# A change to a kernel

A Trainium2 kernel in raw Bass. Each change is traced through the code before it is run; then its result is given, and at the end why.

## The inputs

From the reference program:

~~~python
kernel_name = 'mk_xattn_ffn_d1_seqx_r8_259e78'
~~~

The reference program's inputs, by name, type and shape:

~~~text
x: float32 [4, 512, 128]
ctx_1024: float32 [4, 32, 128]
L0_xattn_Wq: float32 [128, 128]
L0_xattn_Wkv: float32 [128, 256]
L0_xattn_Wout: float32 [128, 128]
L0_xattn_bout: float32 [128]
L0_ffn_slot_query: float32 [1, 16, 128]
L0_ffn_d_Wq: float32 [128, 128]
L0_ffn_d_Wk: float32 [128, 128]
L0_ffn_d_Wv: float32 [128, 128]
L0_ffn_d_Wo: float32 [128, 128]
L0_ffn_d_bq: float32 [128]
L0_ffn_d_bk: float32 [128]
L0_ffn_d_bv: float32 [128]
L0_ffn_d_bo: float32 [128]
L0_ffn_c_Wq: float32 [128, 128]
L0_ffn_c_Wk: float32 [128, 128]
L0_ffn_c_Wv: float32 [128, 128]
L0_ffn_c_Wo: float32 [128, 128]
L0_ffn_c_bq: float32 [128]
L0_ffn_c_bk: float32 [128]
L0_ffn_c_bv: float32 [128]
L0_ffn_c_bo: float32 [128]
L0_ffn_e_ln_g: float32 [16, 128]
L0_ffn_e_ln_b: float32 [16, 128]
L0_ffn_e_W1: float32 [16, 128, 512]
L0_ffn_e_b1: float32 [16, 512]
L0_ffn_e_Wg: float32 [16, 128, 512]
L0_ffn_e_bg: float32 [16, 512]
L0_ffn_e_W2: float32 [16, 512, 128]
L0_ffn_e_b2: float32 [16, 128]
~~~

## The kernel

This version passes the check below. Parts that the changes do not touch are left out, as marked.

~~~python
from contextlib import ExitStack
import concourse.bass as bass
from concourse import mybir
F32 = mybir.dt.float32
BF16 = mybir.dt.bfloat16
ALU = mybir.AluOpType
ACT = mybir.ActivationFunctionType
AX = mybir.AxisListType
P = 128
B = 4
T = 512
NT = T // P
D = 128
H = 16
DH = D // H
MEM = 32
KEYS = MEM + T
S = 16
# ... lines 19 to 21 left out
SCALE = DH ** -0.5
BIG = -1.0e30
HG = 4
NGB = H // HG
NGROUPS = B * NGB
LEAD = 2
TICKS = 14
UNITS = 11
Q_TERMS = [0, 0, 1, 1, 2, 0]
K_TERMS = [0, 1, 0, 1, 0, 2]
SHIFT_ROW = 2 * DH * len(Q_TERMS)
SLOTS = NGROUPS + 2
A_STATS, A_RSTD, A_NORM, A_T, A_Q, A_K, A_V, A_VM = 0, 2, 4, 7, 9, 13, 28, 30
A_END = A_VM + 3
# ... lines 36 to 41 left out
READ = 1
# ... lines 43 to 45 left out
    slot, tick = slot + tick // TICKS, tick % TICKS
# ... lines 47 to 49 left out
    slot, tick = slot + tick // TICKS, tick % TICKS
    at = slot - NGB - 1
    return (at // NGB, at % NGB * TICKS + tick) if at >= 0 and at // NGB < B - 1 else (None, -1)
PROJ_USES = {A_T: "xnT", A_Q: "q", A_K: "k", A_V: "v", A_VM: "vmem"}
def count_uses():
    first = ["ctxT", "kmem"] + [(0, n) for n in PROJ_USES.values()]
    second = []
    for slot in range(-LEAD, SLOTS):
# ... lines 58 to 74 left out
    one = {P_ATT: "att", P_OUT: "out", P_T: "xn2T", P_QC: "qc", P_KD: "kd", P_VD: "vd", P_SUM: "sum"}
    return [(b, one[n])] if n in one else []
# ... lines 77 to 82 stand in the diff
            return ctx.enter_context(nc.sbuf_tensor(name, shape, dt))
# ... lines 84 to 87 left out
        score_bank = [ps(f"score_bank{n}", [P, 512]) for n in range(3)]
        scoreT_bank = [ps(f"scoreT_bank{n}", [P, 512]) for n in range(2)]
        pv_bank = ps("pv_bank", [P, 512])
        area0 = ps("area0", [P, 512])
        area1 = ps("area1", [P, 512])
        x = sb("x", [P, B, NT, D])
        xn = sb("xn", [P, NT, D])
        xnT = sb("xnT", [P, T])
        ctx_in = sb("ctx_in", [P, D])
        ctxT = sb("ctxT", [P, B, HG, MEM])
        wq_cols = sb("wq_cols", [P, D])
        wk_cols = sb("wk_cols", [P, D])
# ... lines 100 to 103 left out
        cw = {n: sb(f"cw_{n}", [P, D]) for n in "qkvo"}
# ... lines 105 to 114 left out
        ident = sb("ident", [P, P])
# ... lines 116 to 120 left out
        zero_rows = sb("zero_rows", [4 * H // 2, T], BF16)
# ... lines 122 to 127 left out
        mhalf = sb("mhalf", [P, NT])
# ... lines 129 to 133 left out
        kp = sb("kp", [P, 3, KEYS], BF16)
        kmem = sb("kmem", [P, 3, B * MEM], BF16)
        res = sb("res", [P, T])
        resk = sb("resk", [P, T])
        q_stack = [sb(f"q_stack{n}", [P, H // 2, T], BF16) for n in range(2)]
# ... lines 139 to 165 left out
        k0 = k_stack[0][:, :, :].rearrange("p h n -> p (h n)").bitcast(F32)
        k1 = k_stack[1][:, :, :].rearrange("p h n -> p (h n)").bitcast(F32)
        q0 = q_stack[0][:, :, :].rearrange("p h n -> p (h n)").bitcast(F32)
# ... lines 169 to 176 left out
        b1_rows = oT[:, :, :]
        bg_rows = q1.rearrange("p (g n) -> p g n", g=NGB)
        hT = probs[0][:, 8, :].rearrange("p (e c) -> p e c", c=32)
        uvT = [probs[0][:, 9, :], probs[0][:, 10, :]]
        ub = [probs[1][:, 8, :], probs[1][:, 9, :]]
        gb = [probs[1][:, 10, :], res[:, :]]
        uv = [resk[:, :], qp[:, 0:2, :].rearrange("p a n -> p (a n)").bitcast(F32)]
        ysb = xn[:, :, :].rearrange("p t d -> p (t d)")
# ... lines 185 to 190 stand in the diff
        o_mv = sb("o_mv", [B * S, 2])
        h_rows = sb("h_rows", [B * S, D])
        o2T = sb("o2T", [P, B, S])
        kcT = sb("kcT", [P, B, S])
        vcT = sb("vcT", [P, B, S])
# ... lines 196 to 202 stand in the diff
        names = ("x_in0 x_in1 attn_w_in ctx_in_sem slot_w_in late_w_in bout_in rows_in w1_in wg_in w2_in b1_in out_done consts pool_const "
                 "stats_done rstd_done vare_done norm_done area0_filled area0_drained area1_filled "
                 "q_first k_first res_done q_second q_third mem_copied kmem_part v_ready scores_ready scores_reduced max_chain "
                 "scoreT_ready exp_done diag_done pv_done oT_copied shift_row slotq_done qd_done "
# ... lines 207 to 213 stand in the diff
         q_first, k_first, res_done, q_second, q_third, mem_copied, kmem_part, v_ready, scores_ready, scores_reduced,
         max_chain, scoreT_ready, exp_done, diag_done, pv_done, oT_copied, shift_row, slotq_done, qd_done,
# ... lines 216 to 222 stand in the diff
        k_stacked = [sem(f"k_stacked{b}") for b in range(B)]
# ... lines 224 to 227 left out
        NK_DMA = 16 * (2 * len(K_TERMS))
# ... lines 229 to 231 left out
        def unit_of_scores(group, k):
# ... lines 233 to 238 stand in the diff
            k = 0 if name[0] < B - 1 else (n - AREA1[(B - 1, "tok", 0)]) % len(finish_banks)
            bank_of[name], previous[name] = finish_banks[k], last_in.get(k)
# ... lines 241 to 251 left out
        def _(sp):
# ... lines 253 to 256 left out
            def stack_q(b, part):
                for t in range(len(Q_TERMS)):
                    if Q_TERMS[t] == part:
                        sp.dma_start(q_stack[b % 2][2 * DH * t:2 * DH * (t + 1), :, :],
                                     qp[:, part, :]).then_inc(q_stacked[b], 16)
            def stack_k(b, part):
                for t in range(len(K_TERMS)):
                    if K_TERMS[t] == part:
                        for g in range(2):
# ... lines 266 to 303 stand in the diff
                if slot == -1:
# ... lines 305 to 308 left out
                    sp.dma_start(db["q"][:, :], i["L0_ffn_d_bq"].rearrange("(d o) -> d o", o=1)).then_inc(slot_w_in, 16)
# ... lines 310 to 317 stand in the diff
                            sp.dma_start(dw[n][:, :], i[f"L0_ffn_d_W{n}"]).then_inc(late_w_in, 16)
                        sp.dma_start(cw[n][:, :], i[f"L0_ffn_c_W{n}"]).then_inc(late_w_in, 16)
# ... lines 320 to 342 left out
            for dst, name in ((bg_rows, "L0_ffn_e_bg"), (b1_rows, "L0_ffn_e_b1")):
                if name == "L0_ffn_e_b1":
                    sp.wait_ge(pv_done, NGROUPS)
# ... lines 346 to 348 left out
                for jj in range(HG):
# ... lines 350 to 356 stand in the diff
            for n in range(2):
                sp.wait_ge(out_sent[n], 16 * B)
        @block.gpsimd
        def _(pool):
# ... lines 361 to 369 left out
            def rstd_of(n, done_stats, v, mvs, r, s_v, s_r):
# ... lines 371 to 373 left out
                nc.gpsimd.tensor_tensor(r, v, mhalf[:, :], ALU.pow).then_inc(s_r, 1)
            def cut(n, parts, left, s_stacked):
                if s_stacked is not None:
                    pool.wait_ge(s_stacked[0], s_stacked[1])
                pool.wait_ge(q_second, n + 1)
                nc.gpsimd.tensor_tensor(parts[2], left, parts[1], ALU.subtract).then_inc(q_third, 1)
            def cut_q(b):
# ... lines 381 to 389 stand in the diff
                pool.wait_ge(exp_done, UNITS * group + (4, 8, 10)[n])
# ... lines 391 to 396 left out
            def add_row(n, b, row, normalised):
                pool.wait_ge(normalised, b + 1)
                xb = x[:, b, :, :]
                nc.gpsimd.tensor_tensor(xb, xb, row[:, :].unsqueeze(1).broadcast_to([P, NT, D]),
                                        ALU.add).then_inc(n, 1)
# ... lines 402 to 415 stand in the diff
            const(nc.gpsimd.affine_select(out=head_of[:, :], in_=head_of[:, :], compare_op=ALU.is_ge, fill=0.0,
                                          base=DH - 1, pattern=[[DH, H]], channel_multiplier=-1))
# ... lines 418 to 461 left out
            nc.gpsimd.tensor_scalar(vare[0:B * S, 0:1], o_mv[:, 1:2], EPS, None, ALU.add).then_inc(o_pool, 1)
            pool.wait_ge(o_pool, 2)
            nc.gpsimd.tensor_tensor(rstd[0:B * S, 0:1], vare[0:B * S, 0:1], mhalf[0:B * S, 0:1],
                                    ALU.pow).then_inc(o_pool, 1)
            pool.wait_ge(kcT_copied, 2)
            for b in range(B):
# ... lines 468 to 481 stand in the diff
            for dst, src in ((wq_cols, wq[:, :]), (wk_cols, wkv[:, 0:D])):
                src = src.rearrange("k (s g d) -> k g d s", s=H // 2, g=2)
                for g in range(2):
                    nc.scalar.activation(dst[:, 64 * g:64 * (g + 1)].rearrange("k (d s) -> k d s", d=DH),
                                         src[:, g, :, :], ACT.Copy).then_inc(cols_done, 1)
            act.wait_ge(area0_filled, AREA0["ctxT"] + 1)
# ... lines 488 to 490 left out
            nc.scalar.activation(kmem[:, 0, :], area0[:, 0:P], ACT.Copy).then_inc(kmem_part, 1)
            def slot_queries():
                act.wait_ge(area0_filled, AREA0["slotT"] + 1)
                nc.scalar.activation(slotsT[:, :], area0[:, 0:S], ACT.Copy).then_inc(area0_drained, 1)
                act.wait_ge(area0_filled, AREA0["slotq"] + 1)
                nc.scalar.activation(qdT[:, :], area0[:, 0:S], ACT.Identity,
                                     bias=db["q"][:, 0:1]).then_inc(area0_drained, 1)
# ... lines 498 to 504 stand in the diff
                        act.wait_ge(q_stacked[b - 1], NQ_DMA[b - 1])
                    nc.scalar.activation(qp[:, 0, :], area0[:, :], ACT.Copy).then_inc(q_first, 1)
                if step == A_Q + 3:
                    act.wait_ge(res_done, 2 * b + 1)
                    nc.scalar.activation(qp[:, 1, :], res[:, :], ACT.Copy).then_inc(q_second, 1)
                if step == A_K + READ:
# ... lines 511 to 517 stand in the diff
                if step == A_V + READ:
                    act.wait_ge(area0_filled, AREA0[(b, "v")] + 1)
                    if b < 2:
                        act.wait_ge(consts, (2, 4)[b])
# ... lines 522 to 528 stand in the diff
                if uses:
                    act_waits, bank = AREA1[uses[0]] + 1, bank_of[uses[0]]
                if n == P_ATT:
                    act.wait_ge(area1_filled, act_waits)
                    nc.scalar.activation(attT[:, :], bank[:, :], ACT.Copy).then_inc(attT_done, 1)
# ... lines 534 to 548 left out
                if n - 1 in P_SD:
                    c = P_SD.index(n - 1)
                    bank = bank_of[(b, "sd", c)]
# ... lines 552 to 557 left out
            def exp_unit(group, u):
# ... lines 559 to 562 left out
                nc.scalar.activation(probs[group % 2][:, u, :], scoreT_bank[m % 2][:, :], ACT.Exp,
                                     scale=SCALE).then_inc(exp_done, 1)
# ... lines 565 to 572 left out
            for slot in range(-LEAD, SLOTS):
                for tick in range(TICKS):
# ... lines 575 to 581 left out
                    if b is not None:
                        project(b, n)
                    b, n = finish_step(slot, tick - READ)
                    if b is not None:
# ... lines 586 to 591 stand in the diff
                                 ACT.Copy).then_inc(hT_copied, 1)
            nc.scalar.activation(o_T[:, :], area1[:, B * S:2 * B * S], ACT.Copy).then_inc(hT_copied, 1)
            def copy_uvT(g):
                act.wait_ge(uvT_ready, g + 1)
# ... lines 596 to 612 stand in the diff
                act.wait_ge(vo_ready, c + 1)
                nc.scalar.activation(vo[:, 2 * c:2 * c + 2, :, :].rearrange("p b c d -> p (b c d)"),
# ... lines 615 to 631 stand in the diff
            shift_bank = area0[:, :].bitcast(BF16)
            def use0(name):
                if AREA0[name]:
                    pe.wait_ge(area0_drained, AREA0[name])
# ... lines 636 to 644 left out
            def slot_queries():
                pe.wait_ge(slot_w_in, 16 * 4)
                use0("slotT")
                nc.tensor.transpose(area0[:, 0:S], slots[:, :], ident[0:S, 0:S]).then_inc(area0_filled, 1)
                use0("slotq")
                nc.tensor.matmul(area0[:, 0:S], dw["q"][:, :], slotsT[:, :], start=True,
# ... lines 651 to 674 stand in the diff
                tile, heads = unit_of_scores(group, k)
                if k == 0 and gl == 0:
                    pe.wait_ge(q_stacked[b], NQ_DMA[b])
                    pe.wait_ge(k_stacked[b], NK_DMA)
                    if b < 2:
                        pe.wait_ge(stack_init, 32 * (b + 1))
# ... lines 681 to 686 stand in the diff
                q, keys = q_stack[b % 2], k_stack[b % 2]
                cols = scores_cols(tile)
                first = True
                def masked(h, t, at, lo, hi):
# ... lines 691 to 693 left out
                    first = False
# ... lines 695 to 711 left out
            def scoreT_unit(group, u):
# ... lines 713 to 718 left out
                bank = scoreT_bank[m % 2]
# ... lines 720 to 758 left out
            def finish(b, n):
                for name in finish_uses(b, n):
                    use1(name)
                    bank = bank_of[name]
# ... lines 763 to 842 left out
            nc.tensor.matmul(area0[0:B * S, 0:D], adT[:, :, :].rearrange("p b s -> p (b s)"), dw["o"][:, :],
                             start=True, stop=True).then_inc(oh_ready, 1)
            pe.wait_ge(o_chain, 7)
# ... lines 846 to 861 stand in the diff
                pe.wait_ge(uv_done, g + 1)
                if g >= 2:
                    pe.wait_ge(uvT_copied, g - 1)
                for c in range(FC):
                    mm = nc.tensor.transpose(scoreT_bank[g % 2][:, P * c:P * (c + 1)], uv[g % 2][:, c::FC], ident[:, :])
                mm.then_inc(uvT_ready, 1)
            def down(g):
                pe.wait_ge(uvT_copied, g + 1)
                if g == 0:
                    pe.wait_ge(w2_in, 16 * S)
                for c in range(FC):
                    for j in range(HG):
                        e = HG * g + j
                        mm = nc.tensor.matmul(pv_bank[32 * j:32 * j + 32, D * g:D * (g + 1)],
                                              uvT[g % 2][:, P * c + 32 * j:P * c + 32 * j + 32],
# ... lines 877 to 901 stand in the diff
                if pair >= 3:
                    pe.wait_ge(c_shifted, pair - 2)
                for r in range(2):
                    t = 2 * half + r
# ... lines 906 to 908 left out
            def c_transpose(pair):
# ... lines 910 to 912 left out
                for c in range(4):
                    mm = nc.tensor.transpose(scoreT_bank[pair % 2][:, P * c:P * (c + 1)],
                                             c_prob[pair % 2][:, P * c:P * (c + 1)], ident[:, :])
                mm.then_inc(c_transposed, 1)
            def c_mix(pair):
                b, half = divmod(pair, 2)
# ... lines 919 to 925 stand in the diff
                                              c_probT[pair % 2][:, P * (2 * r + c):P * (2 * r + c + 1)],
                                              vo[:, b, c, :], start=(c == 0), stop=(c == 1))
                mm.then_inc(c_mixed, 1)
# ... lines 929 to 946 left out
        def _(dve):
            U32 = mybir.dt.uint32
# ... lines 949 to 964 left out
            def values_ones(n):
                for j in range(HG):
                    nc.vector.memset(v_mem[n][32 * j:32 * j + 32, :, 32 * j + DH:32 * j + DH + 1], 1.0).then_inc(ones_set, 1)
                nc.vector.memset(v_aug[n][:, :, :, DH:DH + 1], 1.0).then_inc(consts, 1)
            def project(b, step):
                if step == A_STATS:
                    dve.wait_ge(x_in0 if b == 0 else x_in1, 16 if b == 0 else 16 * (B - 1))
                    norm_stats(b, x[:, b, :, :], stats, mv, stats_done, tile_stats)
                if step == A_NORM:
                    if b:
                        dve.wait_ge(area0_filled, AREA0[(b - 1, "xnT")] + 1)
                    normalise(b, x[:, b, :, :], xn, mv, rstd, rstd_done, norm_done)
                if step == A_Q + 2:
                    dve.wait_ge(q_first, b + 1)
                    if b:
                        dve.wait_ge(q_third, 2 * b - 1)
                    nc.vector.tensor_tensor(res[:, :], area0[:, :], qp[:, 0, :], ALU.subtract).then_inc(res_done, 1)
                    dve.wait_ge(res_done, 2 * b + 1)
                    dve.sem_inc(area0_drained, 1)
                if step == A_K + 2:
# ... lines 985 to 991 stand in the diff
                    dve.wait_ge(area0_filled, AREA0[(b, "vmem")] + 1)
                    dve.wait_ge(ones_set, HG * (1 + (b > 0)))
                    if b >= 2:
                        dve.wait_ge(pv_done, NGB * (b - 1))
                    for j in range(HG):
# ... lines 997 to 1003 stand in the diff
                tile, heads = unit_of_scores(group, k)
                dve.wait_ge(scores_ready, n + 1)
                bank = score_bank[n % 3]
# ... lines 1007 to 1039 left out
            def finish(b, n):
                for name in finish_uses(b, n):
                    filled, bank = AREA1[name] + 1, bank_of[name]
# ... lines 1043 to 1071 left out
                if n in P_PV:
# ... lines 1073 to 1077 left out
                    nc.vector.scalar_tensor_tensor(
                        out=od[:, c, :].rearrange("p (h d) -> p h d", h=H),
                        in0=bank[:, 0:D].rearrange("p (h d) -> p h d", h=H), scalar=sd_r[:, c:c + 1],
                        in1=slot_head[:, c, :].unsqueeze(2).broadcast_to([P, H, DH]),
                        op0=ALU.mult, op1=ALU.mult).then_inc(od_done, 1)
                if n == P_SUM:
                    dve.wait_ge(area1_filled, filled)
# ... lines 1085 to 1101 stand in the diff
                    if slot + LEAD < NGROUPS:
                        reduce_unit(slot + LEAD, tick)
                    if tick == MAX_TICK and slot > -LEAD and slot - 1 + LEAD < NGROUPS:
# ... lines 1105 to 1107 left out
                    if (slot, tick) == (-1, 12):
                        nc.vector.memset(q1[SHIFT_ROW:P, :].bitcast(U32), 0).then_inc(q_zeroed, 1)
                        nc.vector.memset(v_mem[1][:, :, :], 0.0).then_inc(v_zero, 1)
                        nc.vector.memset(zero_rows[:, :], 0.0).then_inc(consts, 1)
                        dve.wait_ge(v_zero, 2)
                        values_ones(1)
                    b, n = projection_step(slot, tick)
                    if b is not None:
                        project(b, n)
# ... lines 1117 to 1126 stand in the diff
            dve.wait_ge(o_chain, 1)
# ... lines 1128 to 1134 left out
            nc.vector.tensor_tensor(h_rows[:, :], h_rows[:, :], ln_g[:, :], ALU.mult).then_inc(o_chain, 1)
# ... lines 1136 to 1148 stand in the diff
                if g >= 2:
                    dve.wait_ge(uvT_ready, g - 1)
                nc.vector.tensor_tensor(uv[g % 2], ub[g % 2], gb[g % 2], ALU.mult).then_inc(uv_done, 1)
            for g in range(NGB):
# ... lines 1153 to 1165 stand in the diff
            dve.wait_ge(kcT_copied, 1)
# ... lines 1167 to 1170 left out
            def c_shift(pair):
                bank = score_bank[pair % 3][:, :].rearrange("p (a s) -> p a s", s=S)
                m = c_max[pair % 2]
# ... lines 1174 to 1189 stand in the diff
            def c_result(pair):
# ... lines 1191 to 1211 stand in the diff
       "L0_ffn_c_bv", "L0_ffn_c_bo", "L0_ffn_e_ln_g", "L0_ffn_e_ln_b", "L0_ffn_e_W1", "L0_ffn_e_b1", "L0_ffn_e_Wg",
# ... lines 1213 to 1227 left out
~~~

## The check

Each version is built for the chip and then run in the instruction-level simulator with its race detector on. The run must end, and the outputs must be finite and agree with the reference within bounds. A version can fail by a data race, a semaphore race, a deadlock, NaN or inf, wrong values, a read of memory that it has not written, or a refusal by the build. The simulator fills memory that was never written with NaN and refuses most reads of bytes that still belong to an earlier tile.

## Change 1, to the kernel above

~~~diff
--- before.py
+++ after.py
@@ -77,6 +77,7 @@
 AREA0, AREA1 = count_uses()
 CAUSAL_MADE = 6
 CONSTS_MADE = CAUSAL_MADE + 7 + P // S
+POOL_PAIRS = 2 * B - 2
 def program(nc, i, out):
     with ExitStack() as ctx:
         def sb(name, shape, dt=F32):
@@ -185,6 +186,7 @@
         kc_heads = pd[:, :, :].rearrange("p c n -> p (c n)").rearrange("p (b h s) -> p b h s", b=B, h=H)
         vc_heads = pdT[:, :, :].rearrange("p c n -> p (c n)").rearrange("p (b h s) -> p b h s", b=B, h=H)
         vo = k0[:, 0:1024].rearrange("p (b c d) -> p b c d", b=B, c=2)
+        table_probe = sb("table_probe", [P, 1])
         o_rows = sb("o_rows", [B * S, D])
         o_T = sb("o_T", [P, B * S])
         o_stats = sb("o_stats", [B * S, 6])
@@ -196,7 +198,7 @@
         c_max = [sb(f"c_max{n}", [P, 2 * H]) for n in range(2)]
         c_sum = [sb(f"c_sum{n}", [P, 2 * H]) for n in range(2)]
         oT_flat = oT[:, :, :]
-        c_exp = [oT_flat[:, 0, :], oT_flat[:, 1, :]]
+        c_exp = [oT_flat[:, 0, :], oT_flat[:, 1, :], k0[:, 1024:1536]]
         c_prob = [oT_flat[:, 2, :], oT_flat[:, 3, :]]
         c_probT = [xnT[:, :], kdT[:, :]]
         y = vd[:, :, :].rearrange("p (a t) d -> p a t d", a=2)
@@ -207,7 +209,7 @@
                  "x_plus stats2_done rstd2_done vare2_done norm2_done rden_done sd_chain sd_exp od_done sum_copied "
                  "o_chain o_pool hT_copied hT_zeroed oh_ready kzero_done x_b tile_stats tile_stats2 v_zero ones_set q_zeroed sd_recip att_done attT_done x_added xn2T_done qc_done kdT_done vd_done pdT_done ad_done c_summing cols_done up_ready silu_in silu_done uv_done uvT_ready uvT_copied y_ready y_copied "
                  "yT_ready o2_done kcT_ready kcT_copied kheads_done vheads_done vo_ready vo_copied c_scored c_reduced c_shifted "
-                 "c_exped c_summed c_normed c_transposed c_copied c_mixed y_done").split()
+                 "c_exped c_summed c_normed c_transposed c_copied c_mixed mix_copied last_y_done y_done").split()
         s = {n: sem(n) for n in names}
         (x_in0, x_in1, attn_w_in, ctx_in_sem, slot_w_in, late_w_in, bout_in, rows_in, w1_in, wg_in, w2_in, b1_in, out_done, consts, pool_const,
          stats_done, rstd_done, vare_done, norm_done, area0_filled, area0_drained, area1_filled,
@@ -216,7 +218,7 @@
          x_plus, stats2_done, rstd2_done, vare2_done, norm2_done, rden_done, sd_chain, sd_exp, od_done, sum_copied,
          o_chain, o_pool, hT_copied, hT_zeroed, oh_ready, kzero_done, x_b, tile_stats, tile_stats2, v_zero, ones_set, q_zeroed, sd_recip, att_done, attT_done, x_added, xn2T_done, qc_done, kdT_done, vd_done, pdT_done, ad_done, c_summing, cols_done, up_ready, silu_in, silu_done, uv_done, uvT_ready, uvT_copied, y_ready, y_copied,
          yT_ready, o2_done, kcT_ready, kcT_copied, kheads_done, vheads_done, vo_ready, vo_copied, c_scored, c_reduced,
-         c_shifted, c_exped, c_summed, c_normed, c_transposed, c_copied, c_mixed, y_done) = (s[n] for n in names)
+         c_shifted, c_exped, c_summed, c_normed, c_transposed, c_copied, c_mixed, mix_copied, last_y_done, y_done) = (s[n] for n in names)
         out_sent = [sem(f"out_sent{n}") for n in range(2)]
         stack_init = sem("stack_init")
         q_stacked = [sem(f"q_stacked{b}") for b in range(B)]
@@ -233,6 +235,9 @@
             return SCORE_UNITS[k]
         def scores_cols(tile):
             return min(MEM + P * (tile + 1), 512)
+        def projection_bank(b, name):
+            first = {"xnT": scoreT_bank[0], "k": score_bank[0], "v": score_bank[1], "vmem": score_bank[2]}
+            return first.get(name, area0) if b == 0 else area0
         finish_banks = [area1, *score_bank, *scoreT_bank]
         bank_of, previous, last_in = {}, {}, {}
         for name, n in AREA1.items():
@@ -266,38 +271,33 @@
                             row = 2 * DH * t + DH * g
                             sp.dma_start(k_stack[b % 2][row:row + DH, g::2, :],
                                          kp[64 * g:64 * (g + 1), part, :]).then_inc(k_stacked[b], 16)
-            def stack_queries(b):
-                if b >= 2:
-                    sp.wait_ge(scoreT_ready, UNITS * NGB * (b - 1))
-                    sp.wait_ge(consts, 4)
-                    sp.dma_start(q_stack[b % 2][SHIFT_ROW:SHIFT_ROW + 4, :, :], zero_rows[:, :]).then_inc(q_stacked[b], 16)
-                sp.wait_ge(q_first, b + 1)
-                stack_q(b, 0)
-                sp.wait_ge(q_second, 2 * b + 1)
-                stack_q(b, 1)
-                sp.wait_ge(q_third, 2 * b + 1)
-                stack_q(b, 2)
-            def stack_keys(b):
-                sp.wait_ge(mem_copied, b + 1)
-                sp.wait_ge(k_first, b + 1)
+            def stack_sequence(b):
                 if b < 2:
                     sp.wait_ge(kzero_done, 2 * (b + 1))
                     sp.wait_ge(consts, 1)
                     for g in range(2):
                         sp.dma_start(k_stack[b][SHIFT_ROW + 2 * g:SHIFT_ROW + 2 * g + 2, g::2, :],
                                      one_rows[:, :]).then_inc(stack_init, 16)
-                stack_k(b, 0)
-                sp.wait_ge(q_second, 2 * b + 2)
-                stack_k(b, 1)
-                sp.wait_ge(q_third, 2 * b + 2)
-                stack_k(b, 2)
+                else:
+                    sp.wait_ge(scoreT_ready, UNITS * NGB * (b - 1))
+                    sp.wait_ge(consts, 4)
+                    sp.dma_start(q_stack[b % 2][SHIFT_ROW:SHIFT_ROW + 4, :, :], zero_rows[:, :]).then_inc(q_stacked[b], 16)
+                for part, (s_q, n_q, s_k, n_k) in enumerate((
+                        (q_first, b + 1, k_first, b + 1),
+                        (q_second, 2 * b + 1, q_second, 2 * b + 2),
+                        (q_third, 2 * b + 1, q_third, 2 * b + 2))):
+                    sp.wait_ge(s_q, n_q)
+                    stack_q(b, part)
+                    if part == 0:
+                        sp.wait_ge(mem_copied, b + 1)
+                    sp.wait_ge(s_k, n_k)
+                    stack_k(b, part)
             def shift_rows(group):
                 sp.wait_ge(area0_drained, AREA0[("shift", group)] + 1)
                 b, gl = divmod(group, NGB)
                 sp.dma_start(q_stack[b % 2][SHIFT_ROW:SHIFT_ROW + 4, 2 * gl:2 * gl + 2, :],
                              shiftT[group % 2][:, :]).then_inc(shift_in[group % 2], 16)
-            stack_queries(0)
-            stack_keys(0)
+            stack_sequence(0)
             for b in range(1, B):
                 sp.dma_start(x[:, b, :, :], i["x"][b].rearrange("(t p) d -> p t d", p=P)).then_inc(x_in1, 16)
             for slot in range(-LEAD, NGROUPS):
@@ -310,8 +310,7 @@
                 if slot > -LEAD and slot - 1 + LEAD < NGROUPS:
                     shift_rows(slot - 1 + LEAD)
                 if slot % NGB == 0 and slot // NGB + 1 < B:
-                    stack_queries(slot // NGB + 1)
-                    stack_keys(slot // NGB + 1)
+                    stack_sequence(slot // NGB + 1)
                 if slot == 2:
                     for n in "qkvo":
                         if n != "q":
@@ -350,7 +349,10 @@
                     src = i[name].rearrange("(g j) f -> j g f", j=HG)[jj].partition_broadcast(32)
                     sp.dma_start(dst[32 * jj:32 * jj + 32, :, :], src).then_inc(b1_in, 16)
             for pair in range(2 * B):
-                sp.wait_ge(y_done, pair + 1)
+                if pair < POOL_PAIRS:
+                    sp.wait_ge(y_done, pair + 1)
+                else:
+                    sp.wait_ge(last_y_done, pair - POOL_PAIRS + 1)
                 b, half = divmod(pair, 2)
                 dst = out[b].rearrange("(h t p) d -> h p t d", h=2, p=P)[half]
                 sp.dma_start(dst, y[:, pair % 2, :, :]).then_inc(out_sent[pair % 2], 16)
@@ -381,9 +383,14 @@
                 cut(2 * b, (None, qp[:, 1, :], qp[:, 2, :]), res[:, :],
                     (q_stacked[b - 1], NQ_DMA[b - 1]) if b else None)
             def cut_k(b):
+                if b:
+                    copy_memory(b)
                 stacked = (k_stacked[b - 1], NK_DMA) if b else None
                 cut(2 * b + 1, (None, kp[:, 1, MEM:], kp[:, 2, MEM:]), resk[:, :], stacked)
-                pool.wait_ge(kmem_part, 3)
+            def copy_memory(b):
+                pool.wait_ge(kmem_part, 4)
+                if b:
+                    pool.wait_ge(k_stacked[b - 1], NK_DMA)
                 nc.gpsimd.tensor_copy(kp[:, :, 0:MEM], kmem[:, :, MEM * b:MEM * (b + 1)]).then_inc(mem_copied, 1)
             def diagonal(group, n):
                 pr = probs[group % 2]
@@ -402,14 +409,15 @@
             zeros = k0.bitcast(mybir.dt.uint32)
             nc.gpsimd.memset(zeros[:, zeros.shape[1] // 2:], 0).then_inc(kzero_done, 1)
             rstd_of(0, stats_done, vare[:, :], mv[:, :, 1], rstd[:, :], vare_done, rstd_done)
-            cut_q(0)
-            cut_k(0)
             const(nc.gpsimd.tensor_copy(identb[:, :], ident[:, :]))
             const(nc.gpsimd.memset(causal[:, :], 0.0))
             const(nc.gpsimd.affine_select(out=causal[:, :], in_=causal[:, :], compare_op=ALU.is_ge, fill=BIG,
                                           base=0, pattern=[[-1, P]], channel_multiplier=1))
             assert made[0] == CAUSAL_MADE
+            copy_memory(0)
             nc.gpsimd.memset(k1.bitcast(mybir.dt.uint32), 0).then_inc(kzero_done, 2)
+            cut_q(0)
+            cut_k(0)
             const(nc.gpsimd.memset(head_of[:, :], 1.0))
             const(nc.gpsimd.affine_select(out=head_of[:, :], in_=head_of[:, :], compare_op=ALU.is_ge, fill=0.0,
                                           base=0, pattern=[[-DH, H]], channel_multiplier=1))
@@ -468,14 +476,23 @@
                 nc.gpsimd.tensor_tensor(vc_heads[:, b, :, :], vcT[:, b, :].unsqueeze(1).broadcast_to([P, H, S]),
                                         head_of[:, :].unsqueeze(2).broadcast_to([P, H, S]),
                                         ALU.mult).then_inc(vheads_done, 1)
+            def add_residual(pair):
+                b, half = divmod(pair, 2)
+                pool.wait_ge(mix_copied, pair + 1)
+                yp = y[:, pair % 2, :, :]
+                nc.gpsimd.tensor_tensor(yp, yp, x[:, b, 2 * half:2 * half + 2, :], ALU.add).then_inc(y_done, 1)
             for pair in range(2 * B):
+                if 0 <= pair - 3 < POOL_PAIRS:
+                    add_residual(pair - 3)
                 pool.wait_ge(c_summed, pair + 1)
                 if pair >= 2:
                     pool.wait_ge(c_transposed, pair - 1)
                 nc.gpsimd.tensor_tensor(c_prob[pair % 2].rearrange("p (a s) -> p a s", s=S),
-                                        c_exp[pair % 2].rearrange("p (a s) -> p a s", s=S),
+                                        c_exp[pair % 3].rearrange("p (a s) -> p a s", s=S),
                                         c_sum[pair % 2][:, :].unsqueeze(2).broadcast_to([P, 2 * H, S]),
                                         ALU.mult).then_inc(c_normed, 1)
+            for pair in range(2 * B - 3, POOL_PAIRS):
+                add_residual(pair)
         @block.scalar
         def _(act):
             act.wait_ge(attn_w_in, 32)
@@ -498,7 +515,7 @@
             def project(b, step):
                 if step == A_T + READ:
                     act.wait_ge(area0_filled, AREA0[(b, "xnT")] + 1)
-                    nc.scalar.activation(xnT[:, :], area0[:, :], ACT.Copy).then_inc(area0_drained, 1)
+                    nc.scalar.activation(xnT[:, :], projection_bank(b, "xnT")[:, :], ACT.Copy).then_inc(area0_drained, 1)
                 if step == A_Q + READ:
                     act.wait_ge(area0_filled, AREA0[(b, "q")] + 1)
                     if b:
@@ -511,7 +528,7 @@
                     act.wait_ge(area0_filled, AREA0[(b, "k")] + 1)
                     if b:
                         act.wait_ge(k_stacked[b - 1], NK_DMA)
-                    nc.scalar.activation(kp[:, 0, MEM:], area0[:, :], ACT.Copy).then_inc(k_first, 1)
+                    nc.scalar.activation(kp[:, 0, MEM:], projection_bank(b, "k")[:, :], ACT.Copy).then_inc(k_first, 1)
                 if step == A_K + 3:
                     act.wait_ge(res_done, 2 * b + 2)
                     nc.scalar.activation(kp[:, 1, MEM:], resk[:, :], ACT.Copy).then_inc(q_second, 1)
@@ -522,7 +539,7 @@
                     if b >= 2:
                         act.wait_ge(pv_done, NGB * (b - 1))
                     nc.scalar.activation(v_aug[b % 2][:, :, :, 0:DH],
-                                         area0[:, :].rearrange("p (t h d) -> p t h d", t=NT, d=DH),
+                                         projection_bank(b, "v")[:, :].rearrange("p (t h d) -> p t h d", t=NT, d=DH),
                                          ACT.Copy).then_inc(area0_drained, 1)
             def finish(b, n):
                 uses = finish_uses(b, n)
@@ -586,6 +603,8 @@
                         finish(b, n)
             for n in range(P_END):
                 finish(B - 1, n)
+            act.wait_ge(pool_const, 1)
+            nc.scalar.activation(table_probe[:, :], mhalf[:, 0:1], ACT.Silu)
             act.wait_ge(oh_ready, 2)
             act.wait_ge(hT_zeroed, 1)
             nc.scalar.activation(hT[:, :, 0:B], area1[:, 0:B * S].rearrange("p (b e) -> p e b", b=B),
@@ -596,17 +615,20 @@
                 if g >= 2:
                     act.wait_ge(y_ready, g - 1)
                 nc.scalar.activation(uvT[g % 2], scoreT_bank[g % 2][:, :], ACT.Copy).then_inc(uvT_copied, 1)
-            for g in range(NGB):
-                for k in range(2):
-                    act.wait_ge(silu_in, 2 * g + k + 1)
-                    t = (ub, gb)[k][g % 2]
-                    nc.scalar.activation(t, t, ACT.Silu).then_inc(silu_done, 1)
-                if g >= 1:
-                    copy_uvT(g - 1)
+            def silu(n):
+                act.wait_ge(silu_in, n + 1)
+                t = (ub, gb)[n % 2][n // 2 % 2]
+                nc.scalar.activation(t, t, ACT.Silu).then_inc(silu_done, 1)
+            for n in range(2 * NGB):
+                silu(n)
+                if n >= 3 and n % 2:
+                    copy_uvT((n - 3) // 2)
             copy_uvT(NGB - 1)
-            act.wait_ge(kcT_ready, 2)
+            nc.scalar.activation(table_probe[:, :], mhalf[:, 0:1], ACT.Exp)
+            act.wait_ge(kcT_ready, 1)
             nc.scalar.activation(kcT[:, :, :].rearrange("p b s -> p (b s)"), area0[:, 0:B * S], ACT.Identity,
                                  bias=cb["k"][:, 0:1]).then_inc(kcT_copied, 1)
+            act.wait_ge(kcT_ready, 2)
             nc.scalar.activation(vcT[:, :, :].rearrange("p b s -> p (b s)"), area0[:, B * S:2 * B * S], ACT.Identity,
                                  bias=cb["v"][:, 0:1]).then_inc(kcT_copied, 1)
             for c in range(2):
@@ -615,17 +637,27 @@
                                      (area1, pv_bank)[c][:, :], ACT.Copy).then_inc(vo_copied, 1)
             def c_exponentiate(pair):
                 act.wait_ge(c_shifted, pair + 1)
-                nc.scalar.activation(c_exp[pair % 2], c_exp[pair % 2], ACT.Exp, scale=SCALE).then_inc(c_exped, 1)
+                nc.scalar.activation(c_exp[pair % 3], c_exp[pair % 3], ACT.Exp, scale=SCALE).then_inc(c_exped, 1)
             def c_copy(pair):
                 act.wait_ge(c_transposed, pair + 1)
                 if pair >= 2:
                     act.wait_ge(c_mixed, pair - 1)
                 nc.scalar.activation(c_probT[pair % 2], scoreT_bank[pair % 2][:, :], ACT.Copy).then_inc(c_copied, 1)
+            def mix_copy(pair):
+                act.wait_ge(c_mixed, pair + 1)
+                if pair >= 2:
+                    act.wait_ge(out_sent[pair % 2], 16 * (pair // 2))
+                nc.scalar.activation(y[:, pair % 2, :, :].rearrange("p t d -> p (t d)"),
+                                     (area0, area1)[pair % 2][:, 0:2 * D], ACT.Copy).then_inc(mix_copied, 1)
             for pair in range(2 * B):
                 c_exponentiate(pair)
+                if 0 <= pair - 3 < POOL_PAIRS:
+                    mix_copy(pair - 3)
                 if pair:
                     c_copy(pair - 1)
             c_copy(2 * B - 1)
+            for pair in range(2 * B - 3, POOL_PAIRS):
+                mix_copy(pair)
         @block.tensor
         def _(pe):
             wv = wkv[:, D:2 * D]
@@ -651,24 +683,26 @@
                                  stop=True).then_inc(area0_filled, 1)
             def project(b, step):
                 if step in PROJ_USES:
-                    use0((b, PROJ_USES[step]))
+                    bank = projection_bank(b, PROJ_USES[step])
+                    if bank is area0:
+                        use0((b, PROJ_USES[step]))
                 if step == A_T:
                     pe.wait_ge(norm_done, b + 1)
                     for t in range(NT):
-                        mm = nc.tensor.transpose(area0[:, P * t:P * (t + 1)], xn[:, t, :], ident[:, :])
+                        mm = nc.tensor.transpose(bank[:, P * t:P * (t + 1)], xn[:, t, :], ident[:, :])
                     mm.then_inc(area0_filled, 1)
                 if step == A_Q:
-                    nc.tensor.matmul(area0[:, :], wq_cols[:, :], xnT[:, :], start=True, stop=True).then_inc(area0_filled, 1)
+                    nc.tensor.matmul(bank[:, :], wq_cols[:, :], xnT[:, :], start=True, stop=True).then_inc(area0_filled, 1)
                 if step == A_K:
-                    nc.tensor.matmul(area0[:, :], wk_cols[:, :], xnT[:, :], start=True, stop=True).then_inc(area0_filled, 1)
+                    nc.tensor.matmul(bank[:, :], wk_cols[:, :], xnT[:, :], start=True, stop=True).then_inc(area0_filled, 1)
                 if step == A_V:
                     for t in range(NT):
-                        mm = nc.tensor.matmul(area0[:, P * t:P * (t + 1)], xnT[:, P * t:P * (t + 1)], wv,
+                        mm = nc.tensor.matmul(bank[:, P * t:P * (t + 1)], xnT[:, P * t:P * (t + 1)], wv,
                                               start=True, stop=True)
                     mm.then_inc(area0_filled, 1)
                 if step == A_VM:
                     mem = ctxT[:, b, :, :].rearrange("p j m -> p (j m)")
-                    nc.tensor.matmul(area0[:, 0:D], mem, wv, start=True, stop=True).then_inc(area0_filled, 1)
+                    nc.tensor.matmul(bank[:, 0:D], mem, wv, start=True, stop=True).then_inc(area0_filled, 1)
             def score_unit(group, k):
                 n = TICKS * group + k
                 b, gl = divmod(group, NGB)
@@ -681,6 +715,7 @@
                         pe.wait_ge(q_zeroed, b + 1)
                     if b == 0:
                         pe.wait_ge(pool_const, CAUSAL_MADE)
+                        pe.wait_ge(area0_drained, AREA0[(0, "vmem")] + 1)
                 if n >= 3:
                     pe.wait_ge(scores_reduced, n - 2)
                 bank = score_bank[n % 3]
@@ -846,16 +881,18 @@
             nc.tensor.transpose(area1[:, 0:B * S], h_rows[:, :], ident[0:B * S, 0:B * S])
             nc.tensor.transpose(area1[:, B * S:2 * B * S], o_rows[:, :], ident[0:B * S, 0:B * S]).then_inc(oh_ready, 1)
             pe.wait_ge(hT_copied, 1)
-            up_banks = score_bank + [area0]
+            up_banks = [*score_bank, area0, area1]
             def up(g, k):
                 n = 2 * g + k
                 if n == 0:
                     pe.wait_ge(w1_in, 16 * S)
                     pe.wait_ge(wg_in, 16 * S)
+                if n == 4:
+                    pe.wait_ge(hT_copied, 2)
                 if n >= len(up_banks):
                     pe.wait_ge(silu_in, n - len(up_banks) + 1)
                 for j in range(HG):
-                    mm = nc.tensor.matmul(up_banks[n % 4][32 * j:32 * j + 32, :], hT[:, HG * g + j, :],
+                    mm = nc.tensor.matmul(up_banks[n % len(up_banks)][32 * j:32 * j + 32, :], hT[:, HG * g + j, :],
                                           (w1, wg)[k][HG * g + j], start=True, stop=True)
                 mm.then_inc(up_ready, 1)
             def turn(g):
@@ -877,25 +914,33 @@
                                               w2[e][:, c, :], start=(c == 0), stop=(c == FC - 1),
                                               skip_group_check=True)
                 mm.then_inc(y_ready, 1)
-            for g in range(NGB):
-                up(g, 0)
-                up(g, 1)
-                if g >= 1:
-                    turn(g - 1)
-                if g >= 2:
-                    down(g - 2)
-            turn(NGB - 1)
-            down(NGB - 2)
-            down(NGB - 1)
-            pe.wait_ge(y_copied, 1)
-            pe.wait_ge(hT_copied, 2)
-            for g in range(NGB):
-                mm = nc.tensor.transpose(area1[:, P * g:P * (g + 1)], ysb[:, P * g:P * (g + 1)], ident[:, :])
-            mm.then_inc(yT_ready, 1)
+            def turn_y(g):
+                pe.wait_ge(y_copied, g + 1)
+                if g == 0:
+                    pe.wait_ge(silu_in, 5)
+                nc.tensor.transpose(area1[:, P * g:P * (g + 1)], ysb[:, P * g:P * (g + 1)],
+                                    ident[:, :]).then_inc(yT_ready, 1)
+            for g, k in ((0, 0), (0, 1), (1, 0), (1, 1), (2, 0)):
+                up(g, k)
+            turn(0)
+            up(2, 1)
+            down(0)
+            turn(1)
+            up(3, 0)
+            down(1)
+            up(3, 1)
+            turn(2)
+            turn_y(0)
+            down(2)
+            turn_y(1)
+            turn(3)
+            turn_y(2)
+            down(3)
+            turn_y(3)
             pe.wait_ge(o2_done, 1)
             o2 = o2T[:, :, :].rearrange("p b s -> p (b s)")
-            nc.tensor.matmul(area0[:, 0:B * S], cw["k"][:, :], o2, start=True, stop=True)
-            nc.tensor.matmul(area0[:, B * S:2 * B * S], cw["v"][:, :], o2, start=True, stop=True).then_inc(kcT_ready, 2)
+            nc.tensor.matmul(area0[:, 0:B * S], cw["k"][:, :], o2, start=True, stop=True).then_inc(kcT_ready, 1)
+            nc.tensor.matmul(area0[:, B * S:2 * B * S], cw["v"][:, :], o2, start=True, stop=True).then_inc(kcT_ready, 1)
             def c_scores(pair):
                 b, half = divmod(pair, 2)
                 pe.wait_ge(kheads_done, b + 1)
@@ -919,7 +964,7 @@
                 pe.wait_ge(c_copied, pair + 1)
                 pe.wait_ge(vo_copied, 2)
                 if pair >= 2:
-                    pe.wait_ge(y_done, pair - 1)
+                    pe.wait_ge(mix_copied, pair - 1)
                 for r in range(2):
                     for c in range(2):
                         mm = nc.tensor.matmul((area0, area1)[pair % 2][:, D * r:D * (r + 1)],
@@ -985,7 +1030,7 @@
                     dve.wait_ge(k_first, b + 1)
                     if b:
                         dve.wait_ge(q_third, 2 * b)
-                    nc.vector.tensor_tensor(resk[:, :], area0[:, :], kp[:, 0, MEM:], ALU.subtract).then_inc(res_done, 1)
+                    nc.vector.tensor_tensor(resk[:, :], projection_bank(b, "k")[:, :], kp[:, 0, MEM:], ALU.subtract).then_inc(res_done, 1)
                     dve.wait_ge(res_done, 2 * b + 2)
                     dve.sem_inc(area0_drained, 1)
                 if step == A_VM + READ:
@@ -997,7 +1042,7 @@
                         rows = slice(32 * j, 32 * j + 32)
                         ins = nc.vector.tensor_copy(
                             v_mem[b % 2][rows, :, 32 * j:32 * j + DH],
-                            area0[rows, 0:D].rearrange("p (g j d) -> p g j d", g=NGB, j=HG)[:, :, j, :])
+                            projection_bank(b, "vmem")[rows, 0:D].rearrange("p (g j d) -> p g j d", g=NGB, j=HG)[:, :, j, :])
                     ins.then_inc(area0_drained, 1)
             def reduce_unit(group, k):
                 n = TICKS * group + k
@@ -1085,17 +1130,20 @@
                     nc.vector.tensor_scalar(adT[:, b, :], bank[:, 0:S], db["v"][:, 0:1], None,
                                             ALU.add).then_inc(ad_done, 1)
             project(0, A_STATS)
-            nc.vector.memset(q0[SHIFT_ROW:P, :].bitcast(U32), 0).then_inc(q_zeroed, 1)
             nc.vector.memset(v_mem[0][:, :, :], 0.0).then_inc(v_zero, 1)
-            dve.wait_ge(v_zero, 1)
-            values_ones(0)
+            project(0, A_NORM)
             dve.wait_ge(kmem_part, 1)
             nc.vector.tensor_tensor(resk[:, 0:P], area0[:, 0:P], kmem[:, 0, :], ALU.subtract).then_inc(kmem_part, 1)
             dve.wait_ge(kmem_part, 2)
-            nc.vector.tensor_copy(kmem[:, 1, :], resk[:, 0:P]).then_inc(area0_drained, 1)
-            dve.wait_ge(area0_drained, AREA0["kmem"] + 1)
+            dve.sem_inc(area0_drained, 1)
+            nc.vector.tensor_copy(kmem[:, 1, :], resk[:, 0:P]).then_inc(kmem_part, 1)
+            dve.wait_ge(kmem_part, 3)
             nc.vector.tensor_tensor(kmem[:, 2, :], resk[:, 0:P], kmem[:, 1, :], ALU.subtract).then_inc(kmem_part, 1)
-            for step in range(A_STATS + 1, A_END):
+            nc.vector.memset(q0[SHIFT_ROW:P, :].bitcast(U32), 0).then_inc(q_zeroed, 1)
+            dve.wait_ge(v_zero, 1)
+            values_ones(0)
+            dve.wait_ge(kmem_part, 4)
+            for step in range(A_NORM + 1, A_END):
                 project(0, step)
             for slot in range(-LEAD, SLOTS):
                 for tick in range(TICKS):
@@ -1117,10 +1165,10 @@
                     b, n = finish_step(slot, tick - READ)
                     if b is not None:
                         finish(b, n)
+            dve.wait_ge(pv_done, NGROUPS - 1)
+            nc.vector.memset(hT, 0.0).then_inc(hT_zeroed, 1)
             for n in range(P_END):
                 finish(B - 1, n)
-            dve.wait_ge(scoreT_ready, UNITS * NGROUPS)
-            nc.vector.memset(hT, 0.0).then_inc(hT_zeroed, 1)
             dve.wait_ge(oh_ready, 1)
             dve.wait_ge(o_pool, 1)
             nc.vector.tensor_tensor(o_rows[:, :], area0[0:B * S, 0:D], slot_rows[:, :], ALU.add).then_inc(o_chain, 1)
@@ -1136,13 +1184,13 @@
             dve.wait_ge(o_chain, 5)
             nc.vector.tensor_tensor(h_rows[:, :], h_rows[:, :], ln_b[:, :], ALU.add).then_inc(o_chain, 1)
             nc.vector.tensor_tensor(o_rows[:, :], o_rows[:, :], b2_rows[:, :], ALU.add).then_inc(o_chain, 1)
-            up_banks = score_bank + [area0]
+            up_banks = [*score_bank, area0, area1]
             def add_bias(g, k):
                 n = 2 * g + k
                 if n == 0:
                     dve.wait_ge(b1_in, 16 * 2 * HG)
                 dve.wait_ge(up_ready, n + 1)
-                nc.vector.tensor_tensor((ub, gb)[k][g % 2], up_banks[n % 4][:, :], (b1_rows, bg_rows)[k][:, g, :],
+                nc.vector.tensor_tensor((ub, gb)[k][g % 2], up_banks[n % len(up_banks)][:, :], (b1_rows, bg_rows)[k][:, g, :],
                                         ALU.add).then_inc(silu_in, 1)
             def times(g):
                 dve.wait_ge(silu_done, 2 * g + 2)
@@ -1153,13 +1201,14 @@
                 if g >= 2:
                     dve.wait_ge(uv_done, g - 1)
                 add_bias(g, 0)
-                add_bias(g, 1)
                 if g:
                     times(g - 1)
+                add_bias(g, 1)
             times(NGB - 1)
-            dve.wait_ge(y_ready, NGB)
-            nc.vector.tensor_copy(ysb, pv_bank[:, :]).then_inc(y_copied, 1)
-            dve.wait_ge(yT_ready, 1)
+            for g in range(NGB):
+                dve.wait_ge(y_ready, g + 1)
+                nc.vector.tensor_copy(ysb[:, P * g:P * (g + 1)], pv_bank[:, P * g:P * (g + 1)]).then_inc(y_copied, 1)
+            dve.wait_ge(yT_ready, NGB)
             nc.vector.tensor_tensor(o2T[:, :, :].rearrange("p b (g j) -> p b g j", g=NGB),
                                     area1[:, :].rearrange("p (g j r) -> p r g j", g=NGB, j=HG)[:, 0:B, :, :],
                                     o_T[:, :].rearrange("p (b g j) -> p b g j", b=B, g=NGB), ALU.add).then_inc(o2_done, 1)
@@ -1174,16 +1223,16 @@
                 dve.wait_ge(c_scored, pair + 1)
                 nc.vector.tensor_reduce(m[:, :], bank, AX.X, ALU.max).then_inc(c_reduced, 1)
                 dve.wait_ge(c_reduced, pair + 1)
-                if pair >= 2:
-                    dve.wait_ge(c_normed, pair - 1)
-                nc.vector.tensor_tensor(c_exp[pair % 2].rearrange("p (a s) -> p a s", s=S), bank,
+                if pair >= 3:
+                    dve.wait_ge(c_normed, pair - 2)
+                nc.vector.tensor_tensor(c_exp[pair % 3].rearrange("p (a s) -> p a s", s=S), bank,
                                         m[:, :].unsqueeze(2).broadcast_to([P, 2 * H, S]),
                                         ALU.subtract).then_inc(c_shifted, 1)
             def c_sums(pair):
                 dve.wait_ge(c_exped, pair + 1)
                 if pair >= 2:
                     dve.wait_ge(c_normed, pair - 1)
-                nc.vector.tensor_reduce(c_sum[pair % 2][:, :], c_exp[pair % 2].rearrange("p (a s) -> p a s", s=S),
+                nc.vector.tensor_reduce(c_sum[pair % 2][:, :], c_exp[pair % 3].rearrange("p (a s) -> p a s", s=S),
                                         AX.X, ALU.add).then_inc(c_summing, 1)
                 dve.wait_ge(c_summing, pair + 1)
                 nc.vector.reciprocal(c_sum[pair % 2][:, :], c_sum[pair % 2][:, :]).then_inc(c_summed, 1)
@@ -1191,21 +1240,18 @@
                 b, half = divmod(pair, 2)
                 dve.wait_ge(c_mixed, pair + 1)
                 dve.wait_ge(x_plus, b + 1)
-                if pair >= 2:
-                    dve.wait_ge(out_sent[pair % 2], 16 * (pair // 2))
+                dve.wait_ge(out_sent[pair % 2], 16 * (pair // 2))
                 nc.vector.tensor_tensor(y[:, pair % 2, :, :].rearrange("p t d -> p (t d)"),
                                         (area0, area1)[pair % 2][:, 0:2 * D],
                                         x[:, b, 2 * half:2 * half + 2, :].rearrange("p t d -> p (t d)"),
-                                        ALU.add).then_inc(y_done, 1)
+                                        ALU.add).then_inc(last_y_done, 1)
             c_shift(0)
             for pair in range(2 * B):
                 if pair + 1 < 2 * B:
                     c_shift(pair + 1)
                 c_sums(pair)
-                if pair >= 2:
-                    c_result(pair - 2)
-            c_result(2 * B - 2)
-            c_result(2 * B - 1)
+            for pair in range(POOL_PAIRS, 2 * B):
+                c_result(pair)
 INS = ["x", "ctx_1024", "L0_xattn_Wq", "L0_xattn_Wkv", "L0_xattn_Wout", "L0_xattn_bout", "L0_ffn_slot_query",
        "L0_ffn_d_Wq", "L0_ffn_d_Wk", "L0_ffn_d_Wv", "L0_ffn_d_Wo", "L0_ffn_d_bq", "L0_ffn_d_bk", "L0_ffn_d_bv",
        "L0_ffn_d_bo", "L0_ffn_c_Wq", "L0_ffn_c_Wk", "L0_ffn_c_Wv", "L0_ffn_c_Wo", "L0_ffn_c_bq", "L0_ffn_c_bk",
~~~

### Trace

1. Hunks in diff order:
- POOL_PAIRS = 6.
- `table_probe` [P,1] is new; `c_exp` gains a third buffer, k0[:, 1024:1536].
- Semaphores `mix_copied` and `last_y_done` are new.
- `projection_bank` puts xnT, k, v, vmem of b=0 into scoreT_bank[0] and score_bank[0..2].
- SP merges the queries and keys stacking, and splits the final sends over two semaphores.
- Pool gets `copy_memory` (kmem_part 4), an earlier k1 memset, and `add_residual`.
- ACT gets table probes, kcT_ready 1 then 2, and `mix_copy`.
- PE gets per-batch banks, a wait before score_unit(0,0), five up banks, a new turn/down/turn_y order, and two kcT increments.
- DVE reorders its start, moves the hT memset earlier, copies ysb in four pieces, rotates c_exp by three, and produces only pairs 6 and 7.

2. Batch 0 banks. AREA0 gives ctxT 0, kmem 1, xnT 2, q 3, k 4, v 5, vmem 6. xnT, k, v and vmem skip `use0`. q stays in area0 and waits area0_drained >= 3, which needs all of ctxT, kmem and xnT, since no later drain can precede q on PE. That same wait covers xnT in SBUF for q, k and v. Could the first scores overwrite an unread bank? `pe.wait_ge(area0_drained, AREA0[(0, "vmem")] + 1)` is 7, which is every drain. Closed.

3. kmem chain. ACT raises kmem_part to 1, DVE to 2, 3 and 4. `dve.sem_inc(area0_drained, 1)` follows the wait for 2, so the area0 read is complete. Pool waits for 4 before reading three parts. Counts agree.

4. kzero_done. The k1 memset adds 2, so could the SP wait for 2 be met without the other half of k0? The k1 memset now follows `rstd_of` (a wait on DVE statistics) and `copy_memory(0)` (a wait that depends on ACT and DVE). The line that zeroes the first half is left out; an early place on either engine is covered.

5. stack_sequence. For b >= 2 the scoreT_ready wait precedes every stack write. mem_copied b+1 precedes the first stack_k. For b > 0, `copy_memory` waits for k_stacked[b-1] before overwriting kp[:, :, 0:MEM]. The intermediate waits are all met by ACT and Pool work that does not need the current batch's stack. No cycle shows.

6. hT memset. hT is probs[0], unit 8. Even groups use probs[0], the last being 14, and pv_done >= 15 covers it. Other aliases are left out. The probes read mhalf; by the end of attention ACT has waited on work long after its making. Between ACT's two writes of table_probe, copy_uvT(3) waits uvT_ready 4, which comes after uv_done 4 and silu_done 8, and so after the first write.

7. Up banks. n = 0..4 take score_bank 0..2, area0, area1. n=4 waits hT_copied 2, so ACT has read both transposes. n=5,6,7 wait silu_in 1,2,3, the drains of n=0,1,2. turn_y(0) waits silu_in 5, so area1 is free. Counts hold.

8. Deadlock in the expert part. PE order ends: turn(2), turn_y(0), down(2), turn_y(1), turn(3), turn_y(2), down(3), turn_y(3). y_copied 1 comes after times(3), which needs silu_done 8, which needs up(3,1); that is issued before turn_y(0). copy_uvT(2) needs turn(2) and y_ready 1, both earlier. down(3) needs copy 3 after turn(3). The order finishes.

9. pv_bank. DVE now does, for g in 0..3: `dve.wait_ge(y_ready, g + 1)`, then copies pv_bank[:, P*g:P*(g+1)]. PE's `down(g)` writes columns D*g of the same bank on all four 32-partition groups. Does DVE ever read while PE writes other columns?
- g=0: the read follows times(3), hence up(3,1) and, in PE order, down(1). down(2) follows turn_y(0), which waits y_copied 1. Closed.
- g=1: y_ready 2 is already met, so the read of columns 128:256 follows the first copy directly. PE, released by y_copied 1, runs turn_y(0) and then down(2). That waits only `pe.wait_ge(uvT_copied, g + 1)` = 3. The wait for y_copied 2 sits in turn_y(1), after down(2).
- g=2: down(3) follows turn_y(2), which waits y_copied 3. Closed.
- g=3: nothing writes afterwards until much later.
So copy 1 and down(2) have no order either way. The Trainium skill's PSUM page states that a TensorE write and a VectorE read in one bank and quadrant collide even at disjoint columns, and asks for guarding by bank. The previous code waited for all four downs.

10. Does uvT_copied 3 order them indirectly? ACT's copy_uvT(2) depends on silu(7), turn(2) and y_ready 1, none of which follows DVE copy 1. Not closed. In time, the second DVE copy starts as turn_y(0) starts, and down(2) comes right behind, so overlap is likely.

11. kcT. PE writes area0[:, 0:64] with one increment, then area0[:, 64:128] with another. ACT now reads area0[:, 0:64] after kcT_ready >= 1. The second matmul needs no further wait, so ACT's read and PE's write meet in bank area0 with no order. This is the same kind of fault, later in the program.

12. Last part. c_exp[pair % 3]: c_shift(3) waits c_normed 1, c_shift(7) waits 5; each frees pair-3. mix_copy(p) waits out_sent for p-2; c_mix(2) waits mix_copied 1, c_mix(7) waits 6, the final count. ACT reaches mix_copy(4) at iteration 7, whose c_mix(4) needs only c_copied 5. SP takes y_done 1..6, then last_y_done 1, 2. out_sent reaches 64 on each parity. add_residual reads x that Pool itself wrote; the later kheads_done, c_scored, c_summed chain returns to Pool, so those writes are complete. y stays ordered through out_sent.

13. Weighing: values and counts hold, and no cycle is found. The faults met are the unordered pair on pv_bank (DVE copy 1 against down(2)) and then the one on area0 (ACT's kcT read against the v matmul). Both use disjoint columns, so the bytes are right but the bank is shared. The forecast is a PSUM bank conflict, first on pv_bank; the doubt is whether the two accesses really overlap in the run.

Verdict before the run: it fails with a data race (chance of passing: 35 in 100).

### Result

The version failed with a data race.

~~~text
PsumBankConflict: PSUM bank conflict (core 0): PE WRITE(pv_bank) and the earlier DVE READ(pv_bank) both use PSUM bank 5, partitions 0-31, and nothing orders them: the earlier instruction is DVE instruction #554 and engine PE is only synchronized with DVE instructions through #553.
Prior Instruction I-4919 : DVE TensorCopy wait:S[y_ready]>=2 out=[dt.float32@xn_set+128:[[512, 128], [1, 128]]] in=[dt.float32@pv_bank_set+128:[[512, 128], [1, 128]]]  update:S[y_copied]++1
Current Instruction I-3674 :  PE Matmult wait:S[uvT_copied]>=3 out=[dt.float32@pv_bank_set+256:[[512, 32], [1, 128]]] in=[dt.float32@probs1_set:[[5632, 128], [1, 128]], dt.float32@probs0_set+4608:[[5632, 128], [1, 32]]] start_tensor_calc=True stop_tensor_calc=False tile_size=(128, 32) tile_position=(0, 0) 
~~~

## Trying a fix

Step 9 names it: DVE copy 1 (`y_ready` >= 2, columns from 128) meets `down(2)` (`uvT_copied` >= 3, columns from 256) in bank 5. `down(2)` belongs after `turn_y(1)`'s wait. Step 11's pair on `area0` is mended too, by giving the v matmul `pv_bank`.

~~~diff
--- before.py
+++ after.py
@@ -630,5 +630,5 @@
                                  bias=cb["k"][:, 0:1]).then_inc(kcT_copied, 1)
             act.wait_ge(kcT_ready, 2)
-            nc.scalar.activation(vcT[:, :, :].rearrange("p b s -> p (b s)"), area0[:, B * S:2 * B * S], ACT.Identity,
+            nc.scalar.activation(vcT[:, :, :].rearrange("p b s -> p (b s)"), pv_bank[:, 0:B * S], ACT.Identity,
                                  bias=cb["v"][:, 0:1]).then_inc(kcT_copied, 1)
             for c in range(2):
@@ -932,6 +932,6 @@
             turn(2)
             turn_y(0)
+            turn_y(1)
             down(2)
-            turn_y(1)
             turn(3)
             turn_y(2)
@@ -941,5 +941,5 @@
             o2 = o2T[:, :, :].rearrange("p b s -> p (b s)")
             nc.tensor.matmul(area0[:, 0:B * S], cw["k"][:, :], o2, start=True, stop=True).then_inc(kcT_ready, 1)
-            nc.tensor.matmul(area0[:, B * S:2 * B * S], cw["v"][:, :], o2, start=True, stop=True).then_inc(kcT_ready, 1)
+            nc.tensor.matmul(pv_bank[:, 0:B * S], cw["v"][:, :], o2, start=True, stop=True).then_inc(kcT_ready, 1)
             def c_scores(pair):
                 b, half = divmod(pair, 2)
~~~

`turn_y(1)` waits for `y_copied` 2, which needs only `down(1)`, so no cycle arises; `down(3)` still follows `turn_y(2)`. `pv_bank` is free once `y_copied` reaches 4, and its next writer, the `vo` matmul, likely waits for `vheads_done`, which Pool raises after `kcT_copied` 2. No count changes. The remaining doubt is the last part, which the failing run never reached: left-out PE order and aliases of `k0`. Passing is likelier than not. Chance of passing: 77 in 100.

The patched version passed the check.

The run bears out both mends together; neither ran alone, and the patched version was not run on a chip. The patch cures the fault, giving up `down(2)` running ahead of copy 1. The forecast's "needs only `down(1)`" is false: DVE reaches copy 1 after `times(NGB - 1)` and copy 0, which need `up(3, 1)` too, also issued earlier, so no cycle follows. The `vo` matmul's wait was a guess at left-out lines.

## Why change 1 failed

The checker refuses a PE write and a DVE read of one PSUM bank and the same partitions when nothing orders them, even at different columns: the message names the bank and the partitions, and its access patterns start at columns 128 and 256. The earlier kernel met the rule on `pv_bank` with one copy behind `dve.wait_ge(y_ready, NGB)`, after all four downs. On `area0` it met it with one `kcT_ready` increment, of 2, after both matmuls.

On a chip the result can be wrong when the two overlap: the Trainium skill's PSUM page has a TensorE write against a VectorE read in one bank and quadrant raise an error, disjoint columns included, with wrong data read. Overlap on a chip: not run.

The trace in hindsight. Step 9 decided it, and the message names exactly its pair. Step 10 rightly ruled out an order through ACT. Step 13's doubt about overlap is settled for the check, whose message objects that nothing orders the pair.

One statement in step 12 is too narrow: `c_mix(4)` needs not only `c_copied` 5 but also `vo_copied` 2 and `mix_copied` 3. ACT makes that third mix copy at iteration 5, so the step's conclusion stands. Step 4 rested on the left-out memset of the first half of k0; step 6 on left-out aliases and the unseen making of `mhalf`; step 12's order for `x` on the left-out calls of `add_row`.

Step 11's second fault was not reached in the failing run, so no message confirms it. The patched version lacks that pair, since its v matmul writes `pv_bank`.

To carry over. When one copy of a PSUM bank after several matmul groups becomes a copy per group, check each copy against every other group's write into that bank and the same partitions, whatever the columns. Either the copy must come after the write, as copy 0 comes after `down(1)`, or the write must come behind a wait that orders it after the copy, directly or through other instructions.
